# Grid graph convolution, causal phase attention and capacity-limited expert routing

A Trainium2 kernel in raw Bass, and a series of changes to it. Each change is traced through the code, then its result is given.

The kernel handles 16 batch entries as 8 pairs in a software pipeline: each `step(p, q, r)` embeds and graph-convolves pair p, runs causal attention with sine phase features on pair q = p - 1, and routes pair r = p - 2 to experts. PE does the products and transposes into PSUM banks A, X, S and R. ACT and DVE empty these banks, and Pool pads the queries and scatters `rows` to expert slots in DRAM, from which a later phase runs the experts. Ordering is by hand: `filled` and `drained` count the uses of each bank, named semaphores such as `xn_ready`, `xn2_ready`, `exp_ready` and `slots_ready` count results per pair, and DVE's `done`/`settle` order its own dependent instructions. The buffer `phk_tok` serves both as `xn2` for pair r and as the transposed key phases of pair q.

## The inputs

The reference program's inputs, by name, type and shape:

~~~text
x: float32 [16, 3, 224, 224]
txt: float32 [16, 512, 64]
L0_tok_W_embed: float32 [192, 64]
L0_tok_b_embed: float32 [64]
L0_tok_W_gcn: float32 [3, 64, 64]
L0_tok_b_gcn: float32 [3, 64]
L0_tok_W_out: float32 [64, 64]
L0_tok_b_out: float32 [64]
L0_tok_edge_index: int32 [2, 3024]
L0_attn_kw1: float32 [64, 64]
L0_attn_kb1: float32 [64]
L0_attn_kw2: float32 [32, 64]
L0_attn_kb2: float32 [32]
L0_attn_qw1: float32 [64, 64]
L0_attn_qb1: float32 [64]
L0_attn_qw2: float32 [32, 64]
L0_attn_qb2: float32 [32]
L0_attn_vw: float32 [64, 64]
L0_attn_vb: float32 [64]
L0_ffn_gate_w: float32 [64, 8]
L0_ffn_gate_b: float32 [8]
L0_ffn_w1: float32 [8, 64, 256]
L0_ffn_b1: float32 [8, 256]
L0_ffn_w2: float32 [8, 256, 64]
L0_ffn_b2: float32 [8, 64]
~~~

## The kernel

This version passes the check below. Parts that the changes do not touch are left out, as marked.

~~~python
import concourse.bass as bass
from concourse import mybir
from contextlib import ExitStack
F32 = mybir.dt.float32
F16 = mybir.dt.float16
I32 = mybir.dt.int32
ALU = mybir.AluOpType
ACT = mybir.ActivationFunctionType
AX = mybir.AxisListType
P = 128
BATCH = 16
PAIRS = BATCH // 2
D = 64
GRID = 28
PATCH = 8
CHANNELS = 3
SIDE = GRID * PATCH
NODES = GRID * GRID
TEXT = 512
L = NODES + TEXT
EDGES = 2 * 2 * GRID * (GRID - 1)
LAYERS = 3
PHASES = 32
EXPERTS = 8
HIDDEN = 256
TOKENS = BATCH * L
CAPACITY = -(-5 * TOKENS // (4 * EXPERTS))
LN_EPS = 1e-5
RSQRT_SEED = float(0x5F3759DF)
PI = 3.141592653589793
NODE_CHUNK, NODE_CHUNKS = 112, NODES // 112
TEXT_CHUNK, TEXT_CHUNKS = 128, TEXT // 128
CHUNKS = NODE_CHUNKS + TEXT_CHUNKS
ROWS = 2 * CHUNKS
GROUPS = [(0, 4, 112, 0), (4, 7, 112, 448), (7, 11, 128, 784)]
SCORE_FILLS = [(0, 1), (2, 3), (4, 5), (6,), (7, 8), (9, 10)]
EDGE_P = 126
EDGE_CHUNKS = EDGES // EDGE_P
EDGE_UNROLL = 4
ROW = 132
ROW_H, ROW_PRB, ROW_TOK = D, 2 * D, 2 * D + 1
NOWHERE = 1 << 20
TILE = 120
TILES = CAPACITY // TILE
STEP_TILES = 3
STEPS = TILES // STEP_TILES
STEP_COLS = STEP_TILES * TILE
EXPERT_PAIRS = EXPERTS // 2
SLOTS = 3
TURNS = STEPS // SLOTS
TOK_USES = ["embed", "hw0", "agg0", "hw1", "agg1", "hw2", "agg2", "out"]
ATT_USES = ["xnT", "q1", "k1", "v", "q2", "k2", "xn2T", "kT", "kv", "out"]
WEIGHT_LOADS = 12 + 2 * (LAYERS + 4 + 4 + 1 + 6 + 4 + 3)
ZEROED = 6
BASE = {0: 8 * PAIRS, 1: 8 * PAIRS, 2: 10 * PAIRS, 3: 10 * PAIRS, 4: 10 * PAIRS, 5: 3 * PAIRS, 7: 2 * PAIRS}
LOOP_STEPS = 125
FFN_LOOP_STEPS = 21
_widths = [("ident", P), ("causal", P), ("position", NODES), ("nodes", NODES), ("rnorm", CHUNKS),
           ("expert_less_8", EXPERTS), ("slot_base", EXPERTS), ("carry", EXPERTS * ROWS), ("token", ROWS),
           ("fold", 1), ("sin_scale", 1), ("sin_bias", 1), ("block_start", NODE_CHUNKS)]
CONST = {}
_at = 0
# ... lines 63 to 65 left out
CONST_COLS = _at
def first_token(chunk):
    return chunk * NODE_CHUNK if chunk < NODE_CHUNKS else NODES + (chunk - NODE_CHUNKS) * TEXT_CHUNK
def tokens_in(chunk):
    return NODE_CHUNK if chunk < NODE_CHUNKS else TEXT_CHUNK
# ... lines 71 to 79 left out
def wait_apart(eng, sem, value, waits):
    eng.wait_ge(sem, value)
    eng.sem_inc(waits, 1)
# ... lines 83 to 85 left out
    def done(self, ins):
        self.n += 1
        ins.then_inc(self.sem, 1)
    def settle(self):
        self.eng.wait_ge(self.sem, self.base + self.n)
    def begin(self, base):
        self.base, self.n = base, 0
def build(nc, d):
    ctx = ExitStack()
    with ctx:
        def sb(name, shape, dt=F32):
            return ctx.enter_context(nc.sbuf_tensor("sb_" + name, shape, dt))
        def sem(name):
            return ctx.enter_context(nc.semaphore(name))
        slots = nc.dram_tensor("expert_slots", [EXPERTS * CAPACITY, ROW], F32, kind="Internal").ap()
        out = d["out"].rearrange("b l d -> (b l) d")
        const = sb("const", [P, CONST_COLS])
        def cst(name, p=P):
            return const[0:p, CONST[name][0]:CONST[name][1]]
        causal16 = sb("causal16", [P, P], F16)
# ... lines 106 to 125 left out
        h0 = sb("h0", [P, CHUNKS, 2, D])
        xn = sb("xn", [P, CHUNKS, 2, D])
        xnT = sb("xnT", [P, L])
        h1q, h1k = sb("h1q", [P, L]), sb("h1k", [P, L])
        tq, tk = sb("tq", [P, L]), sb("tk", [P, L])
        phq, phk = sb("phq", [P, L]), sb("phk", [P, L])
        phq_pad = sb("phq_pad", [P, 2, L])
        phk_tok = sb("phk_tok", [P, CHUNKS, P])
        xn2 = phk_tok
        v_pad = sb("v_pad", [P, CHUNKS, 4, D])
        state = sb("state", [P, CHUNKS, P])
        h1 = sb("h1", [P, ROWS, D])
        masked = sb("masked", [P, 3, 4, P])
        rows = sb("rows", [P, ROWS, ROW])
        small = sb("small", [P, 24, ROWS])
        stats = sb("stats", [P, ROWS, 6])
        route = sb("route", [P, 8, ROWS * EXPERTS])
        onehot16 = sb("onehot16", [P, ROWS * EXPERTS], F16)
        base = sb("base", [P, EXPERTS])
        slot_idx = sb("slot_idx", [P, ROWS], I32)
# ... lines 146 to 176 left out
        TB, HB, YB = 7, [0, 1, 2, 3], [4, 5]
        bank = [ctx.enter_context(nc.psum_tensor(f"bank{i}", [P, 512], F32)) for i in range(8)]
        A, X, S, R = [0, 1], [2, 3, 4], [5, 6], 7
# ... lines 180 to 199 left out
        adj_ready = sem("adj_ready")
        xn_ready = sem("xn_ready")
        folded = sem("folded")
        phq_ready = sem("phq_ready")
        phk_ready = sem("phk_ready")
        phq_padded = sem("phq_padded")
        xn2_ready = sem("xn2_ready")
        h0_kept = sem("h0_kept")
        h1_in_rows = sem("h1_in_rows")
        shifted_ready = sem("shifted_ready")
        exp_ready = sem("exp_ready")
        onehot_ready = sem("onehot_ready")
        slots_ready = sem("slots_ready")
        rows_scattered = sem("rows_scattered")
        h1_written = sem("h1_written")
        rows_free = sem("rows_free")
        expert_xn_loaded = [sem(f"expert_xn_loaded{u}") for u in range(SLOTS)]
        rows_loaded = [sem(f"rows_loaded{u}") for u in range(SLOTS)]
        y_ready = sem("y_ready")
        y_scattered = [sem(f"y_scattered{u}") for u in range(SLOTS)]
        pool_steps = sem("pool_steps")
        pool_waits, dve_waits = sem("pool_waits"), sem("dve_waits")
        block = ctx.enter_context(nc.Block())
        def att_fill(q, use):
            if use == "xn2T":
                if isinstance(q, int) and q == PAIRS - 1:
# ... lines 226 to 230 left out
            return q * len(ATT_USES) + at
        def att_filled(eng, q, use, g):
            eng.wait_ge(filled[X[g]], att_fill(q, use) + 1)
        def att_free(eng, q, use, g):
            eng.wait_ge(drained[X[g]], att_fill(q, use) + 1)
        def att_drained(eng, q, use, g):
            eng.wait_ge(drained[X[g]], att_fill(q, use) + 2)
        def tok_filled(eng, p, use, h):
            eng.wait_ge(filled[A[h]], p * len(TOK_USES) + TOK_USES.index(use) + 1)
        def tok_free(eng, p, use, h):
            eng.wait_ge(drained[A[h]], p * len(TOK_USES) + TOK_USES.index(use) + 1)
        def score_filled(eng, q, f):
            eng.wait_ge(filled[S[f % 2]], q * 3 + f // 2 + 1)
        def score_free(eng, q, f):
            eng.wait_ge(drained[S[f % 2]], q * 3 + f // 2 + 1)
        def score_drained(eng, q, f):
            eng.wait_ge(drained[S[f % 2]], q * 3 + f // 2 + 2)
        def route_filled(eng, r, use):
            eng.wait_ge(filled[R], r * 2 + use + 1)
        def route_free(eng, r, use):
            eng.wait_ge(drained[R], r * 2 + use + 1)
        def route_drained(eng, r, use):
            eng.wait_ge(drained[R], r * 2 + use + 2)
        def score_view(f, n):
            return bank[S[f % 2]][0:n, :].rearrange("p (k n) -> p k n", n=P)[:, :, 0:n]
        HALVES = [(0, 4, 0, 448), (4, 7, 448, 336)]
        @block.sync
        def _(sp):
# ... lines 259 to 268 left out
            for b in range(2):
# ... lines 270 to 280 left out
                for i, v in enumerate(cols):
                    sp.dma_start(bias[half, i:i + 1], v.unsqueeze(1)).then_inc(weights_loaded, 16)
                for i, name in ((6, "qb2"), (7, "kb2")):
                    for r in range(2):
                        at = b * D + r * PHASES
                        sp.dma_start(bias[at:at + PHASES, i:i + 1], d[name].unsqueeze(1)).then_inc(weights_loaded, 16)
                for tile, name in ((out_b, "b_out"), (v_b, "vb"), (gate_b, "gate_b")):
                    sp.dma_start(tile[:, b, :], d[name].partition_broadcast(P)).then_inc(weights_loaded, 16)
            sp.wait_ge(blank_ready, 1)
            for e in range(EXPERTS):
                for h in range(2):
                    n = CAPACITY // 2
                    part = slots[e * CAPACITY + h * n:e * CAPACITY + (h + 1) * n, :]
                    sp.dma_start(part.rearrange("(p n) r -> p n r", p=60), blank).then_inc(blank_written, 16)
            for e in range(EXPERTS):
                at = D * (e % 2)
# ... lines 297 to 311 left out
            def load_text(p):
                for b in range(2):
                    src = d["txt"][bass.ds(p * 2 + b, 1)].rearrange("o (t p) d -> p (o t) d", p=TEXT_CHUNK)
                    sp.dma_start(h0[:, NODE_CHUNKS:, b, :], src).then_inc(text_loaded, 16)
            def store_h1(q):
                for b in range(2):
                    dst = d["out"][bass.ds(q * 2 + b, 1)]
                    src = rows[:, :, ROW_H:ROW_H + D].rearrange("p (c b) d -> p c b d", b=2)[:, :, b, :]
                    sp.dma_start(dst[:, 0:NODES].rearrange("o (c p) d -> p (o c) d", p=NODE_CHUNK),
                                 src[0:NODE_CHUNK, 0:NODE_CHUNKS]).then_inc(h1_written, 16)
                    sp.dma_start(dst[:, NODES:L].rearrange("o (c p) d -> p (o c) d", p=TEXT_CHUNK),
                                 src[:, NODE_CHUNKS:]).then_inc(h1_written, 16)
            load_image(0)
            sp.wait_ge(zeroed, 2)
# ... lines 326 to 328 left out
            def turn(p, r):
# ... lines 330 to 334 left out
                if r is not None:
                    sp.wait_ge(slots_ready, r + 1)
                    sp.wait_ge(h1_in_rows, r + 1)
                    store_h1(r)
            turn(1, None)
# ... lines 340 to 342 left out
            for r in (PAIRS - 2, PAIRS - 1):
                sp.wait_ge(slots_ready, r + 1)
                sp.wait_ge(h1_in_rows, r + 1)
                store_h1(r)
            sp.wait_ge(rows_scattered, PAIRS * ROWS * 16)
            def expert_tiles(step, v):
                ep, i, u = step
# ... lines 350 to 382 left out
        def _(pool):
# ... lines 384 to 395 left out
            pool.memset(v_pad[:, :, :, :].rearrange("p a b c -> p (a b c)"), 0.0).then_inc(zeroed, 1)
            pool.memset(rows[:, :, :].rearrange("p a b -> p (a b)"), 0.0).then_inc(zeroed, 1)
            def pad_queries(q):
                for g, (c0, c1, n, t0) in enumerate(GROUPS):
                    w = (c1 - c0) * n
                    wait_apart(pool, phq_ready, 3 * q + g + 1, pool_waits)
                    for b in range(2):
                        half = slice(b * D, b * D + D)
                        ins = pool.tensor_scalar(phq_pad[half, b, t0:t0 + w], phq[half, t0:t0 + w], 1.0, 0.0,
                                                 ALU.mult, ALU.add)
                        ins.then_inc(phq_padded, 1)
                wait_apart(pool, phq_padded, 6 * q + 6, pool_waits)
            def scatter_rows(q):
                pool.wait_ge(slots_ready, q + 1)
                wait_apart(pool, h1_in_rows, q + 1, pool_waits)
                for r in range(ROWS):
                    n = tokens_in(r // 2)
                    pool.indirect_dma_start(
                        slots, bass.IndirectOffsetOnAxis(ap=slot_idx[0:n, r:r + 1], axis=0), rows[0:n, r, :], None,
                        bounds_check=EXPERTS * CAPACITY - 1, oob_is_err=False).then_inc(rows_scattered, 16)
            pool.wait_ge(zeroed, ZEROED)
            pool.wait_ge(blank_written, 2 * 16 * EXPERTS)
            pool.sem_inc(rows_free, 1)
            def route_rows(r):
                scatter_rows(r)
                pool.wait_ge(rows_scattered, (r + 1) * ROWS * 16)
                pool.wait_ge(h1_written, (r + 1) * 4 * 16)
                pool.sem_inc(rows_free, 1)
# ... lines 424 to 429 left out
            with pool.Fori(0, EXPERT_PAIRS * TURNS) as m:
                for u in range(SLOTS):
                    wait_apart(pool, y_ready, m * SLOTS + u + 1, pool_waits)
                    for v in range(2):
                        for n in range(STEP_TILES):
# ... lines 435 to 442 left out
        def _(act):
            def copy_tok_hw(p, l):
                for h, (s0, s1, _, _) in enumerate(HALVES):
                    tok_filled(act, p, f"hw{l}", h)
                    act.activation(hw[:, s0:s1, :],
                                   bank[A[h]][0:NODE_CHUNK, 0:(s1 - s0) * P].rearrange("p (s n) -> p s n", n=P),
                                   ACT.Copy).then_inc(drained[A[h]], 1)
            def att_columns(q, use, dst, func, col):
                for g, (c0, c1, n, t0) in enumerate(GROUPS):
                    w = (c1 - c0) * n
                    att_filled(act, q, use, g)
                    b = {} if col is None else {"bias": bias[:, col:col + 1]}
                    act.activation(dst[:, t0:t0 + w], bank[X[g]][:, 0:w], func, **b).then_inc(drained[X[g]], 1)
            def sines(q, src, dst, first, ready):
                for g, (c0, c1, n, t0) in enumerate(GROUPS):
                    w = (c1 - c0) * n
                    act.wait_ge(folded, 6 * q + first + g + 1)
                    act.activation(dst[:, t0:t0 + w], src[:, t0:t0 + w], ACT.Sin, bias=cst("sin_bias"),
                                   scale=cst("sin_scale")).then_inc(ready, 1)
            def step(p, q, r):
                if q is not None:
                    act.activation(junk[0][:, :], cst("sin_bias"), ACT.Silu)
                    att_columns(q, "xnT", xnT, ACT.Copy, None)
                    att_columns(q, "q1", h1q, ACT.Tanh, 4)
                    att_columns(q, "k1", h1k, ACT.Tanh, 5)
                if p is not None:
                    copy_tok_hw(p, 0)
                if q is not None:
                    att_columns(q, "q2", tq, ACT.Tanh, 6)
                    att_columns(q, "k2", tk, ACT.Tanh, 7)
                if r is not None:
                    act.wait_ge(rows_free, r + 1)
                    act.wait_ge(xn2_ready, 3 * r + 3)
                    act.activation(rows[:, :, 0:D], xn2[:, :, :].rearrange("p c (b d) -> p (c b) d", d=D), ACT.Copy)
                    att_columns(r, "xn2T", xnT, ACT.Copy, None)
                if p is not None:
                    copy_tok_hw(p, 1)
                if q is not None:
                    sines(q, tk, phk, 3, phk_ready)
                    sines(q, tq, phq, 0, phq_ready)
                if r is not None:
                    act.wait_ge(shifted_ready, r + 1)
                    act.activation(route[:, 1, :], route[:, 0, :], ACT.Exp).then_inc(exp_ready, 1)
                if q is not None:
                    for g, (c0, c1, n, _) in enumerate(GROUPS):
                        att_filled(act, q, "kT", g)
                        act.activation(phk_tok[0:n, c0:c1, :],
                                       bank[X[g]][0:n, 0:(c1 - c0) * P].rearrange("p (c n) -> p c n", n=P),
                                       ACT.Copy).then_inc(drained[X[g]], 1)
                if r is not None:
                    act.activation(rows[:, :, ROW_H:ROW_H + D], h1[:, :, :], ACT.Copy).then_inc(h1_in_rows, 1)
                if p is not None:
                    copy_tok_hw(p, 2)
                if q is not None:
                    if r is not None:
                        act.wait_ge(h1_in_rows, r + 1)
                    act.activation(h1[:, :, :], h0[:, :, :, :].rearrange("p c b d -> p (c b) d"), ACT.Copy)\
                        .then_inc(h0_kept, 1)
            act.wait_ge(consts_loaded, 16)
            act.wait_ge(weights_loaded, WEIGHT_LOADS * 16)
            step(0, None, None)
            step(1, 0, None)
            with act.Fori(2, PAIRS) as it:
                step(it, it - 1, it - 2)
            step(None, PAIRS - 1, PAIRS - 2)
            step(None, None, PAIRS - 1)
            def copy_columns(step):
                act.wait_ge(filled[TB], BASE[TB] + number(step) + 1)
                act.activation(xT[step[2]], bank[TB][:, 0:STEP_COLS], ACT.Copy).then_inc(drained[TB], 1)
            def relu_hidden(step):
                for v, h in ((0, 0), (0, 1), (1, 0)):
                    b = HB[2 * v + h]
                    act.wait_ge(filled[b], BASE[b] + number(step) + 1)
                    act.activation(mid[step[2]][:, v, h, :], bank[b][:, 0:STEP_COLS], ACT.Relu,
                                   bias=b1_col[:, 2 * step[0] + v, h:h + 1]).then_inc(drained[b], 1)
            def expert_step(step):
                if later(step, 2):
                    copy_columns(later(step, 2))
                if later(step, 1):
                    relu_hidden(later(step, 1))
            act.wait_ge(expert_w_loaded, EXPERTS * 4 * 16)
            copy_columns((0, 0, 0))
            copy_columns((0, 0, 1))
# ... lines 526 to 533 left out
        def _(pe):
# ... lines 535 to 569 left out
            def embed(p):
                pe.wait_ge(image_loaded, (p + 1) * 12 * 16)
                for h in range(2):
                    tok_free(pe, p, "embed", h)
                    g0, g1 = ((0, 16), (16, 28))[h]
                    for m in range(4):
                        ins = pe.matmul(bank[A[h]][:, 0:(g1 - g0) * GRID], embed_w[:, m, :],
                                        image[:, g0:g1, 2 * m:SIDE:PATCH], start=(m == 0), stop=(m == 3))
                    ins.then_inc(filled[A[h]], 1)
            def node_products(p, use, w):
                for h, (s0, s1, _, _) in enumerate(HALVES):
                    tok_free(pe, p, use, h)
                    for s in range(s0, s1):
                        ins = pe.matmul(bank[A[h]][0:NODE_CHUNK, (s - s0) * P:(s - s0 + 1) * P],
                                        hT[:, s * NODE_CHUNK:(s + 1) * NODE_CHUNK], w, start=True, stop=True)
                    ins.then_inc(filled[A[h]], 1)
            def aggregate(p, l, h, banded):
                if h == 0:
                    for k in range(2):
                        tok_free(pe, p, f"agg{l}", k)
                d0, d1, n0, w = HALVES[h]
                if banded:
                    for d in range(d0, d1):
                        near = range(max(d - 1, 0), min(d + 2, NODE_CHUNKS))
                        for s in near:
                            ins = pe.matmul(bank[A[h]][:, (d - d0) * NODE_CHUNK:(d - d0 + 1) * NODE_CHUNK], hw[:, s, :],
                                            adj[:, s, d * NODE_CHUNK:(d + 1) * NODE_CHUNK],
                                            start=(s == near[0]), stop=(s == near[-1]))
                else:
                    for s in range(NODE_CHUNKS):
                        ins = pe.matmul(bank[A[h]][:, 0:w], hw[:, s, :], adj[:, s, n0:n0 + w],
                                        start=(s == 0), stop=(s == NODE_CHUNKS - 1))
                ins.then_inc(filled[A[h]], 1)
            def turn_tokens(q, use, src, ready):
                for g, (c0, c1, n, _) in enumerate(GROUPS):
                    pe.wait_ge(ready, 3 * q + g + 1)
                    att_free(pe, q, use, g)
                    for c in range(c0, c1):
                        ins = pe.transpose(bank[X[g]][:, (c - c0) * n:(c - c0 + 1) * n], src(c, n),
                                           cst("ident")[0:n, 0:n])
                    ins.then_inc(filled[X[g]], 1)
            def project(q, use, w, src):
                for g, (c0, c1, n, t0) in enumerate(GROUPS):
                    cols = (c1 - c0) * n
                    att_free(pe, q, use, g)
                    ins = pe.matmul(bank[X[g]][:, 0:cols], w[:, :], src[:, t0:t0 + cols], start=True, stop=True)
                    ins.then_inc(filled[X[g]], 1)
            def values(q):
# ... lines 618 to 640 left out
            def scores(q, f):
                score_free(pe, q, f)
                g = 0 if f < 2 else 1 if f < 4 else 2
                pe.wait_ge(phq_padded, 6 * q + 2 * g + 2)
                for j, c in enumerate(SCORE_FILLS[f]):
                    t, n = first_token(c), tokens_in(c)
                    ins = pe.matmul(score_view(f, n)[:, 2 * j:2 * j + 2, :], phk[:, t:t + n],
                                    phq_pad[:, :, t:t + n], start=True, stop=True)
                ins.then_inc(filled[S[f % 2]], 1)
            def retrieve(q, f):
                score_drained(pe, q, f)
                for j, c in enumerate(SCORE_FILLS[f]):
                    t, n = first_token(c), tokens_in(c)
                    g = [i for i, G in enumerate(GROUPS) if G[0] <= c < G[1]][0]
                    c0, c1 = GROUPS[g][0:2]
                    if c == c0:
                        att_free(pe, q, "out", g)
                    o = bank[X[g]][0:n, (c - c0) * P:(c - c0 + 1) * P]
                    if c:
                        pe.matmul(o, phq[:, t:t + n], state[:, c, :], start=True, stop=False)
                    for b in range(2):
                        ins = pe.matmul(o, masked[0:n, f % 3, 2 * j + b, 0:n], v_pad[0:n, c, 2 * b:2 * b + 2, :],
                                        start=(c == 0 and b == 0), stop=(b == 1))
                    if c == c1 - 1:
                        ins.then_inc(filled[X[g]], 1)
# ... lines 666 to 674 left out
            def counts(q):
                route_free(pe, q, 1)
                pe.wait_ge(onehot_ready, q + 1)
                nodes, all_cols = NODE_CHUNKS * 2 * EXPERTS, ROWS * EXPERTS
                for k, lhs in enumerate((causal16, ones16)):
                    for n, lo, hi in ((NODE_CHUNK, 0, nodes), (TEXT_CHUNK, nodes, all_cols)):
                        ins = pe.matmul(bank[R][:, k * all_cols + lo:k * all_cols + hi], lhs[0:n, :],
                                        onehot16[0:n, lo:hi], start=True, stop=True)
                ins.then_inc(filled[R], 1)
            def step(p, q, r, banded):
                if p is not None:
                    embed(p)
                if q is not None:
                    turn_tokens(q, "xnT", lambda c, n: xn[0:n, c, :, :].rearrange("p b d -> p (b d)"),
                                xn_ready)
                    project(q, "q1", q1_w, xnT)
                    project(q, "k1", k1_w, xnT)
                if p is not None:
                    node_products(p, "hw0", gcn_w[:, 0, :])
                if q is not None:
                    values(q)
                    project(q, "q2", q2_w, h1q)
                    project(q, "k2", k2_w, h1k)
                if p is not None:
                    aggregate(p, 0, 0, banded)
                    aggregate(p, 0, 1, banded)
                if r is not None:
                    turn_tokens(r, "xn2T", lambda c, n: xn2[0:n, c, :], xn2_ready)
                if p is not None:
                    node_products(p, "hw1", gcn_w[:, 1, :])
                if r is not None:
                    gates(r)
                if q is not None:
                    key_rows(q)
                if p is not None:
                    aggregate(p, 1, 0, banded)
                    aggregate(p, 1, 1, banded)
                if q is not None:
                    key_values(q)
                if p is not None:
                    node_products(p, "hw2", gcn_w[:, 2, :])
                if q is not None:
                    scores(q, 0)
                    scores(q, 1)
                if p is not None:
                    aggregate(p, 2, 0, banded)
                if r is not None:
                    counts(r)
                if p is not None:
                    aggregate(p, 2, 1, banded)
                if q is not None:
                    retrieve(q, 0)
                    scores(q, 2)
                if p is not None:
                    node_products(p, "out", out_w[:, :])
                if q is not None:
                    for f in range(1, 6):
                        retrieve(q, f)
                        if f + 2 < 6:
                            scores(q, f + 2)
# ... lines 735 to 798 left out
        def _(dve):
# ... lines 800 to 836 left out
            def rsqrt(y, v, vh, t):
                done(dve.tensor_scalar(vh, v, -0.5, None, ALU.mult))
                done(dve.tensor_scalar(y.bitcast(I32), v.bitcast(I32), -0.5, RSQRT_SEED, ALU.mult, ALU.add))
                settle()
                for _ in range(3):
                    done(dve.tensor_tensor(t, y, y, ALU.mult))
                    settle()
                    done(dve.tensor_tensor(t, t, vh, ALU.mult))
                    settle()
                    done(dve.scalar_tensor_tensor(y, t, 1.5, y, ALU.add, ALU.mult))
                    settle()
# ... lines 848 to 879 left out
            dve.wait_ge(weights_loaded, WEIGHT_LOADS * 16)
            done(dve.tensor_scalar(pos_b[:, :], cst("position"), bias[:, 0:1], None, ALU.add))
            dve.wait_ge(zeroed, ZEROED)
            dve.wait_ge(adj_ready, 1)
            settle()
            for b in range(8):
                dve.sem_inc(drained[b], 1)
            def row_stats(src, r0, r1):
                for r in range(r0, r1):
                    done(dve.bn_stats(stats[:, r, :], src[:, r, :]))
            def layer_norm(src, dst, ready):
                settle()
                me, mo, se, so = (stats[:, :, k] for k in (1, 4, 2, 5))
                mean, dm, var, t, y, vh = (small[:, k, :] for k in range(6))
                done(dve.tensor_tensor(mean, me, mo, ALU.add))
                done(dve.tensor_tensor(dm, me, mo, ALU.subtract))
                done(dve.tensor_tensor(var, se, so, ALU.add))
                settle()
                done(dve.tensor_scalar(mean, mean, 0.5, None, ALU.mult))
                done(dve.tensor_tensor(dm, dm, dm, ALU.mult))
                done(dve.tensor_scalar(var, var, 1.0 / D, LN_EPS, ALU.mult, ALU.add))
                settle()
                wide = mean.unsqueeze(2).to_broadcast([P, ROWS, D])
                done(dve.tensor_tensor(dst, src, wide, ALU.subtract))
                done(dve.scalar_tensor_tensor(var, dm, 0.25, var, ALU.mult, ALU.add))
                settle()
                rsqrt(y, var, vh, t)
                for c0, c1, _, _ in GROUPS:
                    part = slice(2 * c0, 2 * c1)
                    dve.tensor_tensor(dst[:, part, :], dst[:, part, :],
                                      y[:, part].unsqueeze(2).to_broadcast([P, 2 * (c1 - c0), D]), ALU.mult)\
                        .then_inc(ready, 1)
            h0_rows = h0[:, :, :, :].rearrange("p c b d -> p (c b) d")
            xn2_rows = xn2[:, :, :].rearrange("p c (b d) -> p (c b) d", d=D)
            xn_rows = xn[:, :, :, :].rearrange("p c b d -> p (c b) d")
            def store_embedding(p):
                for h, (_, _, n0, w) in enumerate(HALVES):
                    tok_filled(dve, p, "embed", h)
                    dve.tensor_tensor(hT[:, n0:n0 + w], bank[A[h]][:, 0:w], pos_b[:, n0:n0 + w], ALU.add)\
                        .then_inc(drained[A[h]], 1)
            def relu_nodes(p, l):
                for h, (_, _, n0, w) in enumerate(HALVES):
                    tok_filled(dve, p, f"agg{l}", h)
                    dve.tensor_scalar(hT[:, n0:n0 + w], bank[A[h]][:, 0:w], bias[:, l + 1:l + 2], 0.0,
                                      ALU.add, ALU.max).then_inc(drained[A[h]], 1)
# ... lines 925 to 941 left out
            def store_values(q):
                for g, (c0, c1, n, _) in enumerate(GROUPS):
                    att_filled(dve, q, "v", g)
                    dve.tensor_tensor(v_pad[0:n, c0:c1, 0:4:3, :],
                                      bank[X[g]][0:n, 0:(c1 - c0) * P].rearrange("p (c b d) -> p c b d", b=2, d=D),
                                      v_b[0:n].unsqueeze(1).to_broadcast([n, c1 - c0, 2, D]),
                                      ALU.add).then_inc(drained[X[g]], 1)
            def fold(q, use, t):
                for g, (c0, c1, n, t0) in enumerate(GROUPS):
                    w = (c1 - c0) * n
                    att_drained(dve, q, use, g)
                    dve.scalar_tensor_tensor(t[:, t0:t0 + w], t[:, t0:t0 + w], cst("fold"), t[:, t0:t0 + w],
                                             ALU.mult, ALU.max).then_inc(folded, 1)
            def add_states(q):
                for g, (c0, c1, _, _) in enumerate(GROUPS):
                    att_filled(dve, q, "kv", g)
                    for c in range(c0, c1):
                        at = (c - c0) * P
                        if c < CHUNKS - 1:
                            for b in range(2):
                                half = slice(b * D, b * D + D)
                                new, part = state[half, c + 1, half], bank[X[g]][half, at + b * D:at + b * D + D]
                                if c == 0:
                                    done(dve.tensor_copy(new, part))
                                else:
                                    done(dve.tensor_tensor(new, part, state[half, c, half], ALU.add))
                            settle()
                    dve.tensor_copy(junk[1][:, :], bank[X[g]][:, 0:1]).then_inc(drained[X[g]], 1)
            def mask_scores(q, f):
                score_filled(dve, q, f)
                n, k = tokens_in(SCORE_FILLS[f][0]), 2 * len(SCORE_FILLS[f])
                dve.tensor_tensor(masked[0:n, f % 3, 0:k, 0:n], score_view(f, n)[:, 0:k, :],
                                  cst("causal", n)[:, 0:n].unsqueeze(1).to_broadcast([n, k, n]), ALU.mult)\
                    .then_inc(drained[S[f % 2]], 1)
            def add_retrieved(q, g):
                c0, c1, n, _ = GROUPS[g]
                att_filled(dve, q, "out", g)
                dve.wait_ge(h0_kept, q + 1)
                for c in range(c0, c1):
                    ins = dve.scalar_tensor_tensor(
                        h1[0:n, 2 * c:2 * c + 2, :],
                        bank[X[g]][0:n, (c - c0) * P:(c - c0 + 1) * P].rearrange("p (b d) -> p b d", b=2),
                        cst("rnorm", n)[:, c:c + 1], h1[0:n, 2 * c:2 * c + 2, :], ALU.mult, ALU.add)
                ins.then_inc(drained[X[g]], 1)
            def norm_h1(r):
                for g in range(3):
                    att_drained(dve, r, "out", g)
                row_stats(h1, 0, ROWS)
                layer_norm(h1[:, :, :], xn2_rows, xn2_ready)
            def by_expert(k):
                return route[:, k, :].rearrange("p (r e) -> p r e", e=EXPERTS)
            def wide(x):
                return x.unsqueeze(2).to_broadcast([P, ROWS, EXPERTS])
            def wide_e(x):
                return x.unsqueeze(1).to_broadcast([P, ROWS, EXPERTS])
            def shift_logits(q):
                route_filled(dve, q, 0)
                for n, c0, c1 in ((NODE_CHUNK, 0, NODE_CHUNKS), (TEXT_CHUNK, NODE_CHUNKS, CHUNKS)):
                    ins = dve.tensor_tensor(route[0:n, 2, 16 * c0:16 * c1].rearrange("p (c k) -> p c k", k=16),
                                            bank[R][0:n, 16 * c0:16 * c1].rearrange("p (c k) -> p c k", k=16),
                                            gate_b[0:n].rearrange("p b e -> p (b e)").unsqueeze(1)
                                            .to_broadcast([n, c1 - c0, 16]), ALU.add)
                    if c0:
                        ins.then_inc(drained[R], 1)
                    else:
                        done(ins)
                route_drained(dve, q, 0)
                settle()
                done(dve.tensor_reduce(small[:, 6, :], by_expert(2), AX.X, ALU.max))
                settle()
                dve.tensor_tensor(by_expert(0), by_expert(2), wide(small[:, 6, :]), ALU.subtract).then_inc(shifted_ready, 1)
            def choose(q):
                dve.wait_ge(exp_ready, q + 1)
                total, inv, prb, idx = (small[:, k, :] for k in (7, 8, 9, 10))
                done(dve.tensor_reduce(total, by_expert(1), AX.X, ALU.add))
                settle()
                done(dve.reciprocal(inv, total))
                settle()
                done(dve.tensor_tensor(by_expert(2), by_expert(1), wide(inv), ALU.mult))
                settle()
                done(dve.tensor_reduce(prb, by_expert(2), AX.X, ALU.max))
                settle()
                done(dve.tensor_tensor(by_expert(3), by_expert(2), wide(prb), ALU.is_ge))
                dve.wait_ge(rows_free, q + 1)
                done(dve.tensor_copy(rows[:, :, ROW_PRB], prb))
                settle()
                done(dve.tensor_tensor(by_expert(3), by_expert(3), wide_e(cst("expert_less_8")), ALU.mult))
                settle()
                done(dve.tensor_reduce(idx, by_expert(3), AX.X, ALU.min))
                settle()
                done(dve.tensor_tensor(by_expert(4), wide_e(cst("expert_less_8")), wide(idx), ALU.is_equal))
                settle()
                dve.tensor_copy(onehot16[:, :], route[:, 4, :]).then_inc(onehot_ready, 1)
            def place(q):
                route_filled(dve, q, 1)
                n = ROWS * EXPERTS
                order = "p (c b e) -> p e b c"
                done(dve.tensor_copy(route[:, 5, :].rearrange("p (e b c) -> p e b c", e=EXPERTS, b=2),
                                     bank[R][:, n:2 * n].rearrange(order, b=2, e=EXPERTS)))
                settle()
                done(dve.tensor_tensor_scan(route[:, 6, :], cst("carry"), route[:, 5, :], 0.0, ALU.mult, ALU.add))
                settle()
                done(dve.tensor_tensor(route[:, 5, :], route[:, 6, :], route[:, 5, :], ALU.subtract))
                settle()
                b3 = route[:, 5, :].rearrange("p (e r) -> p e r", e=EXPERTS)
                done(dve.tensor_tensor(b3, b3, base[:, :].unsqueeze(2).to_broadcast([P, EXPERTS, ROWS]), ALU.add))
                settle()
                done(dve.tensor_tensor(base[:, :], base[:, :],
                                       route[:, 6, :].rearrange("p (e r) -> p e r", e=EXPERTS)[:, :, ROWS - 1], ALU.add))
                dve.tensor_tensor(route[:, 7, :].rearrange("p (c b e) -> p c b e", b=2, e=EXPERTS)[:, :, 0, :],
                                  bank[R][:, 0:n].rearrange("p (c b e) -> p c b e", b=2, e=EXPERTS)[:, :, 0, :],
                                  route[:, 5, :].rearrange("p (e b c) -> p c b e", e=EXPERTS, b=2)[:, :, 0, :], ALU.add)
                dve.tensor_tensor(route[:, 7, :].rearrange("p (c b e) -> p c b e", b=2, e=EXPERTS)[:, :, 1, :],
                                  bank[R][:, 0:n].rearrange("p (c b e) -> p c b e", b=2, e=EXPERTS)[:, :, 1, :],
                                  route[:, 5, :].rearrange("p (e b c) -> p c b e", e=EXPERTS, b=2)[:, :, 1, :], ALU.add)\
                    .then_inc(drained[R], 1)
                route_drained(dve, q, 1)
                done(dve.tensor_scalar(route[:, 6, :], route[:, 7, :], float(CAPACITY), float(NOWHERE), ALU.is_gt, ALU.mult))
                done(dve.tensor_tensor(by_expert(7), by_expert(7), wide_e(cst("slot_base")), ALU.add))
                settle()
                done(dve.tensor_tensor(route[:, 7, :], route[:, 7, :], route[:, 6, :], ALU.add))
                settle()
                done(dve.tensor_tensor(route[:, 7, :], route[:, 7, :], route[:, 4, :], ALU.mult))
                settle()
                done(dve.tensor_reduce(small[:, 11, :], by_expert(7), AX.X, ALU.add))
                done(dve.tensor_copy(rows[:, :, ROW_TOK].bitcast(I32), cst("token")))
                settle()
                done(dve.tensor_scalar(cst("token"), cst("token"), float(2 * L), None, ALU.add))
                dve.tensor_copy(slot_idx[:, :], small[:, 11, :]).then_inc(slots_ready, 1)
                settle()
            def step(p, q, r):
                if p is not None:
                    store_embedding(p)
                if r is not None:
                    norm_h1(r)
                if q is not None:
                    store_values(q)
                    fold(q, "q2", tq)
                    fold(q, "k2", tk)
                if p is not None:
                    relu_nodes(p, 0)
                if r is not None:
                    shift_logits(r)
                if p is not None:
                    relu_nodes(p, 1)
                if r is not None:
                    choose(r)
                if q is not None:
                    add_states(q)
                if q is not None:
                    mask_scores(q, 0)
                    mask_scores(q, 1)
                if p is not None:
                    relu_nodes(p, 2)
                if r is not None:
                    place(r)
                if q is not None:
                    mask_scores(q, 2)
                if p is not None:
                    store_nodes(p)
                    text_stats(p)
                if q is not None:
                    mask_scores(q, 3)
                    add_retrieved(q, 0)
                    mask_scores(q, 4)
                    mask_scores(q, 5)
                if p is not None:
                    node_stats(p)
                if q is not None:
                    add_retrieved(q, 1)
                    add_retrieved(q, 2)
                if p is not None:
                    layer_norm(h0_rows, xn_rows, xn_ready)
            step(0, None, None)
            step(1, 0, None)
            total = steps.n
            with dve.Fori(2, PAIRS) as it:
                steps.begin((it - 2) * LOOP_STEPS + total)
                step(it, it - 1, it - 2)
                assert steps.n == LOOP_STEPS, steps.n
            steps.begin(total + (PAIRS - 2) * LOOP_STEPS)
            step(None, PAIRS - 1, PAIRS - 2)
            step(None, None, PAIRS - 1)
# ... lines 1125 to 1183 left out
def constants():
# ... lines 1185 to 1202 left out
    put("token", np.repeat(first, 2)[None] + np.tile([0, L], CHUNKS)[None] + p[:, None])
# ... lines 1204 to 1209 left out
def kernel(**inputs):
# ... lines 1211 to 1225 left out
    d = {n: nc.dram_tensor("in_" + n, a.shape, mybir.dt.from_np(a.dtype), kind="ExternalInput").ap()
         for n, a in arrays.items()}
    d["out"] = nc.dram_tensor("out_rows", (BATCH, L, D), F32, kind="ExternalOutput").ap()
# ... lines 1229 to 1232 left out
~~~

## The check

Each version is built for the chip and then run in the instruction-level simulator with its race detector on. The run must end, and the outputs must be finite and agree with the reference within bounds. A version can fail by a data race (a PSUM bank conflict among them), a semaphore race, a deadlock, NaN or inf, wrong values, a read of memory that it has not written, or a refusal by the build. The simulator fills memory that was never written with NaN and refuses most reads of bytes that still belong to an earlier tile.

## Change 1, to the kernel above

~~~diff
--- before.py
+++ after.py
@@ -131,7 +131,7 @@
         phq, phk = sb("phq", [P, L]), sb("phk", [P, L])
         phq_pad = sb("phq_pad", [P, 2, L])
         phk_tok = sb("phk_tok", [P, CHUNKS, P])
-        xn2 = phk_tok
+        xn2 = xn[:, :, :, :].rearrange("p c b d -> p c (b d)")
         v_pad = sb("v_pad", [P, CHUNKS, 4, D])
         state = sb("state", [P, CHUNKS, P])
         h1 = sb("h1", [P, ROWS, D])
@@ -205,7 +205,7 @@
         phq_padded = sem("phq_padded")
         xn2_ready = sem("xn2_ready")
         h0_kept = sem("h0_kept")
-        h1_in_rows = sem("h1_in_rows")
+        h1_in_rows, norm_in_rows = sem("h1_in_rows"), sem("norm_in_rows")
         shifted_ready = sem("shifted_ready")
         exp_ready = sem("exp_ready")
         onehot_ready = sem("onehot_ready")
@@ -407,7 +407,8 @@
                 wait_apart(pool, phq_padded, 6 * q + 6, pool_waits)
             def scatter_rows(q):
                 pool.wait_ge(slots_ready, q + 1)
-                wait_apart(pool, h1_in_rows, q + 1, pool_waits)
+                pool.wait_ge(h1_in_rows, q + 1)
+                wait_apart(pool, norm_in_rows, q + 1, pool_waits)
                 for r in range(ROWS):
                     n = tokens_in(r // 2)
                     pool.indirect_dma_start(
@@ -471,9 +472,6 @@
                     att_columns(q, "q2", tq, ACT.Tanh, 6)
                     att_columns(q, "k2", tk, ACT.Tanh, 7)
                 if r is not None:
-                    act.wait_ge(rows_free, r + 1)
-                    act.wait_ge(xn2_ready, 3 * r + 3)
-                    act.activation(rows[:, :, 0:D], xn2[:, :, :].rearrange("p c (b d) -> p (c b) d", d=D), ACT.Copy)
                     att_columns(r, "xn2T", xnT, ACT.Copy, None)
                 if p is not None:
                     copy_tok_hw(p, 1)
@@ -489,15 +487,20 @@
                         act.activation(phk_tok[0:n, c0:c1, :],
                                        bank[X[g]][0:n, 0:(c1 - c0) * P].rearrange("p (c n) -> p c n", n=P),
                                        ACT.Copy).then_inc(drained[X[g]], 1)
+                if p is not None:
+                    copy_tok_hw(p, 2)
                 if r is not None:
+                    act.wait_ge(rows_free, r + 1)
                     act.activation(rows[:, :, ROW_H:ROW_H + D], h1[:, :, :], ACT.Copy).then_inc(h1_in_rows, 1)
-                if p is not None:
-                    copy_tok_hw(p, 2)
                 if q is not None:
                     if r is not None:
                         act.wait_ge(h1_in_rows, r + 1)
                     act.activation(h1[:, :, :], h0[:, :, :, :].rearrange("p c b d -> p (c b) d"), ACT.Copy)\
                         .then_inc(h0_kept, 1)
+                if r is not None:
+                    act.wait_ge(xn2_ready, 3 * r + 3)
+                    act.activation(rows[:, :, 0:D], xn[:, :, :, :].rearrange("p c b d -> p (c b) d"), ACT.Copy)\
+                        .then_inc(norm_in_rows, 1)
             act.wait_ge(consts_loaded, 16)
             act.wait_ge(weights_loaded, WEIGHT_LOADS * 16)
             step(0, None, None)
@@ -887,7 +890,7 @@
             def row_stats(src, r0, r1):
                 for r in range(r0, r1):
                     done(dve.bn_stats(stats[:, r, :], src[:, r, :]))
-            def layer_norm(src, dst, ready):
+            def layer_norm(src, dst, ready, between=None):
                 settle()
                 me, mo, se, so = (stats[:, :, k] for k in (1, 4, 2, 5))
                 mean, dm, var, t, y, vh = (small[:, k, :] for k in range(6))
@@ -903,6 +906,8 @@
                 done(dve.tensor_tensor(dst, src, wide, ALU.subtract))
                 done(dve.scalar_tensor_tensor(var, dm, 0.25, var, ALU.mult, ALU.add))
                 settle()
+                if between:
+                    between()
                 rsqrt(y, var, vh, t)
                 for c0, c1, _, _ in GROUPS:
                     part = slice(2 * c0, 2 * c1)
@@ -910,7 +915,6 @@
                                       y[:, part].unsqueeze(2).to_broadcast([P, 2 * (c1 - c0), D]), ALU.mult)\
                         .then_inc(ready, 1)
             h0_rows = h0[:, :, :, :].rearrange("p c b d -> p (c b) d")
-            xn2_rows = xn2[:, :, :].rearrange("p c (b d) -> p (c b) d", d=D)
             xn_rows = xn[:, :, :, :].rearrange("p c b d -> p (c b) d")
             def store_embedding(p):
                 for h, (_, _, n0, w) in enumerate(HALVES):
@@ -983,11 +987,10 @@
                         bank[X[g]][0:n, (c - c0) * P:(c - c0 + 1) * P].rearrange("p (b d) -> p b d", b=2),
                         cst("rnorm", n)[:, c:c + 1], h1[0:n, 2 * c:2 * c + 2, :], ALU.mult, ALU.add)
                 ins.then_inc(drained[X[g]], 1)
-            def norm_h1(r):
+            def h1_stats(r):
                 for g in range(3):
                     att_drained(dve, r, "out", g)
                 row_stats(h1, 0, ROWS)
-                layer_norm(h1[:, :, :], xn2_rows, xn2_ready)
             def by_expert(k):
                 return route[:, k, :].rearrange("p (r e) -> p r e", e=EXPERTS)
             def wide(x):
@@ -1073,10 +1076,16 @@
                 if p is not None:
                     store_embedding(p)
                 if r is not None:
-                    norm_h1(r)
+                    h1_stats(r)
                 if q is not None:
                     store_values(q)
+                if r is not None:
+                    if q is not None:
+                        att_filled(dve, q, "xnT", 2)
+                    layer_norm(h1[:, :, :], xn_rows, xn2_ready, q is not None and (lambda: fold(q, "q2", tq)))
+                elif q is not None:
                     fold(q, "q2", tq)
+                if q is not None:
                     fold(q, "k2", tk)
                 if p is not None:
                     relu_nodes(p, 0)
@@ -1093,8 +1102,6 @@
                     mask_scores(q, 1)
                 if p is not None:
                     relu_nodes(p, 2)
-                if r is not None:
-                    place(r)
                 if q is not None:
                     mask_scores(q, 2)
                 if p is not None:
@@ -1111,7 +1118,11 @@
                     add_retrieved(q, 1)
                     add_retrieved(q, 2)
                 if p is not None:
+                    if r is not None:
+                        dve.wait_ge(norm_in_rows, r + 1)
                     layer_norm(h0_rows, xn_rows, xn_ready)
+                if r is not None:
+                    place(r)
             step(0, None, None)
             step(1, 0, None)
             total = steps.n
~~~

The change makes xn2 a view of xn, copies it into rows at the end of ACT's step under norm_in_rows, runs fold inside layer_norm, and moves place(r) to the end of DVE's step. Two things are to be checked: whether every layer_norm write of xn follows the previous pair's copy into rows, and whether every wait on slots_ready and rows_free can be met.

`xn` is now written by both `layer_norm` calls on DVE: from `h0_rows` for pair p and from `h1` for pair r. ACT's copy of `xn` into `rows` is the last instruction of its step and increments `norm_in_rows`. In a step with both p and r, `dve.wait_ge(norm_in_rows, r + 1)` puts the `h0_rows` write after that copy, and the next step's `h1` write follows it.

DVE's `step(None, PAIRS - 1, PAIRS - 2)` has no p. It writes `xn` for pair 6 and never waits for `norm_in_rows` at 7. `step(None, None, PAIRS - 1)` has no q, so `att_filled(dve, q, "xnT", 2)` is skipped too, and `h1_stats` waits only for `drained[X[g]]`, which `add_retrieved` on DVE raised. The newest ACT work DVE has awaited is `h0_kept` at 8, one instruction before ACT's copy for pair 6. Pair 7's `ALU.subtract` is thus unordered against that read of `xn`.

`place(r)` raises `slots_ready` to r + 1 at the end of the step, after which `route_rows(r)` raises `rows_free` to r + 2. `choose` and ACT need that value only for pair r + 1, so these waits can be met.

Verdict: it fails with a data race.

Result: the version failed with a data race.

~~~text
RaceCondition: Single-core race (core 0)
WRITE(sb_xn) without proper synchronization with prior op READ(sb_xn) which is Activation instruction #298, but this WRITE is only synchronized with Activation instructions through #297.
Prior Instruction I-1399 : ACT Activation wait:S[xn2_ready]>=21 out=[dt.float32@sb_rows_set:[[2904, 128], [132, 22], [1, 64]]] in=[dt.float32@sb_xn_set:[[1408, 128], [1, 1408]], 0, 1, 0] func=ActivationFunctionType.Copy  update:S[norm_in_rows]++1
Current Instruction I-5891 : DVE TensorTensor wait:S[dve_steps]>=1007 out=[dt.float32@sb_xn_set:[[1408, 128], [1, 1408]]] in=[dt.float32@sb_h1_set:[[1408, 128], [1, 1408]], dt.float32@sb_small_set:[[528, 128], [1, 22], [0, 64]]] op=AluOpType.subtract  update:S[dve_steps]++1
~~~

## Change 2, to the kernel above

~~~diff
--- before.py
+++ after.py
@@ -472,7 +472,7 @@
                     att_columns(q, "k2", tk, ACT.Tanh, 7)
                 if r is not None:
                     act.wait_ge(rows_free, r + 1)
-                    act.wait_ge(xn2_ready, 3 * r + 3)
+                    act.wait_ge(xn2_ready, r + 1)
                     act.activation(rows[:, :, 0:D], xn2[:, :, :].rearrange("p c (b d) -> p (c b) d", d=D), ACT.Copy)
                     att_columns(r, "xn2T", xnT, ACT.Copy, None)
                 if p is not None:
~~~

The change lowers the count of xn2_ready for which ACT waits before it copies xn2 into rows, from 3 * r + 3 to r + 1. Two things are to be checked: whether xn2_ready at r + 1 means that layer_norm has written every group of xn2 for pair r, and whether any other wait already passed by ACT orders the copy after those writes.

`layer_norm` ends in a loop over the three entries of `GROUPS`, and each multiply carries `.then_inc(ready, 1)`. `xn2_ready` therefore stands at 3r before pair r and at 3r + 3 after it. ACT now asks for r + 1. For r = 0 that is the first group alone. For r of 1 or more, r + 1 does not exceed 3r, so earlier pairs satisfy it: pair 7 asks for 8 when pairs 0 to 6 have already given 21.

While q is not None, ACT first passes `att_columns(q, "q2", tq, ACT.Tanh, 6)`, whose bank had to be freed by `store_values(q)`, which DVE issues after `norm_h1(r)`. In `step(None, None, PAIRS - 1)` that chain is missing. The only other wait before the copy is `rows_free` at 8. Pool gives it after `slots_ready` at 7, which comes from `place(6)`, and DVE issues `place(6)` before `add_retrieved` and `norm_h1` of pair 7.

So ACT reads all of `xn2`, which is `phk_tok`, with nothing ordering the read after pair 7's three multiplies.

Verdict: it fails with a data race.

Result: the version failed with a data race.

~~~text
RaceCondition: Single-core race (core 0)
READ(sb_phk_tok) without proper synchronization with prior op WRITE(sb_phk_tok) which is DVE instruction #1569, but this READ is only synchronized with DVE instructions through #1510.
Prior Instruction I-5906 : DVE TensorTensor out=[dt.float32@sb_phk_tok_set+896:[[1408, 128], [1, 512]]] in=[dt.float32@sb_phk_tok_set+896:[[1408, 128], [1, 512]], dt.float32@sb_small_set+102:[[528, 128], [1, 8], [0, 64]]] op=AluOpType.mult  update:S[xn2_ready]++1
Current Instruction I-1394 : ACT Activation wait:S[xn2_ready]>=8 out=[dt.float32@sb_rows_set:[[2904, 128], [132, 22], [1, 64]]] in=[dt.float32@sb_phk_tok_set:[[1408, 128], [1, 1408]], 0, 1, 0] func=ActivationFunctionType.Copy 
~~~

## Change 3, to the kernel above

~~~diff
--- before.py
+++ after.py
@@ -53,7 +53,7 @@
 WEIGHT_LOADS = 12 + 2 * (LAYERS + 4 + 4 + 1 + 6 + 4 + 3)
 ZEROED = 6
 BASE = {0: 8 * PAIRS, 1: 8 * PAIRS, 2: 10 * PAIRS, 3: 10 * PAIRS, 4: 10 * PAIRS, 5: 3 * PAIRS, 7: 2 * PAIRS}
-LOOP_STEPS = 125
+LOOP_STEPS = 128
 FFN_LOOP_STEPS = 21
 _widths = [("ident", P), ("causal", P), ("position", NODES), ("nodes", NODES), ("rnorm", CHUNKS),
            ("expert_less_8", EXPERTS), ("slot_base", EXPERTS), ("carry", EXPERTS * ROWS), ("token", ROWS),
@@ -472,7 +472,7 @@
                     att_columns(q, "k2", tk, ACT.Tanh, 7)
                 if r is not None:
                     act.wait_ge(rows_free, r + 1)
-                    act.wait_ge(xn2_ready, 3 * r + 3)
+                    act.wait_ge(xn2_ready, r + 1)
                     act.activation(rows[:, :, 0:D], xn2[:, :, :].rearrange("p c (b d) -> p (c b) d", d=D), ACT.Copy)
                     att_columns(r, "xn2T", xnT, ACT.Copy, None)
                 if p is not None:
@@ -480,15 +480,14 @@
                 if q is not None:
                     sines(q, tk, phk, 3, phk_ready)
                     sines(q, tq, phq, 0, phq_ready)
-                if r is not None:
-                    act.wait_ge(shifted_ready, r + 1)
-                    act.activation(route[:, 1, :], route[:, 0, :], ACT.Exp).then_inc(exp_ready, 1)
-                if q is not None:
                     for g, (c0, c1, n, _) in enumerate(GROUPS):
                         att_filled(act, q, "kT", g)
                         act.activation(phk_tok[0:n, c0:c1, :],
                                        bank[X[g]][0:n, 0:(c1 - c0) * P].rearrange("p (c n) -> p c n", n=P),
                                        ACT.Copy).then_inc(drained[X[g]], 1)
+                if r is not None:
+                    act.wait_ge(shifted_ready, r + 1)
+                    act.activation(route[:, 1, :], route[:, 0, :], ACT.Exp).then_inc(exp_ready, 1)
                 if r is not None:
                     act.activation(rows[:, :, ROW_H:ROW_H + D], h1[:, :, :], ACT.Copy).then_inc(h1_in_rows, 1)
                 if p is not None:
@@ -600,9 +599,8 @@
                         ins = pe.matmul(bank[A[h]][:, 0:w], hw[:, s, :], adj[:, s, n0:n0 + w],
                                         start=(s == 0), stop=(s == NODE_CHUNKS - 1))
                 ins.then_inc(filled[A[h]], 1)
-            def turn_tokens(q, use, src, ready):
+            def turn_tokens(q, use, src):
                 for g, (c0, c1, n, _) in enumerate(GROUPS):
-                    pe.wait_ge(ready, 3 * q + g + 1)
                     att_free(pe, q, use, g)
                     for c in range(c0, c1):
                         ins = pe.transpose(bank[X[g]][:, (c - c0) * n:(c - c0 + 1) * n], src(c, n),
@@ -685,8 +683,8 @@
                 if p is not None:
                     embed(p)
                 if q is not None:
-                    turn_tokens(q, "xnT", lambda c, n: xn[0:n, c, :, :].rearrange("p b d -> p (b d)"),
-                                xn_ready)
+                    pe.wait_ge(xn_ready, q + 1)
+                    turn_tokens(q, "xnT", lambda c, n: xn[0:n, c, :, :].rearrange("p b d -> p (b d)"))
                     project(q, "q1", q1_w, xnT)
                     project(q, "k1", k1_w, xnT)
                 if p is not None:
@@ -699,7 +697,8 @@
                     aggregate(p, 0, 0, banded)
                     aggregate(p, 0, 1, banded)
                 if r is not None:
-                    turn_tokens(r, "xn2T", lambda c, n: xn2[0:n, c, :], xn2_ready)
+                    pe.wait_ge(xn2_ready, r + 1)
+                    turn_tokens(r, "xn2T", lambda c, n: xn2[0:n, c, :])
                 if p is not None:
                     node_products(p, "hw1", gcn_w[:, 1, :])
                 if r is not None:
@@ -718,10 +717,9 @@
                     scores(q, 1)
                 if p is not None:
                     aggregate(p, 2, 0, banded)
+                    aggregate(p, 2, 1, banded)
                 if r is not None:
                     counts(r)
-                if p is not None:
-                    aggregate(p, 2, 1, banded)
                 if q is not None:
                     retrieve(q, 0)
                     scores(q, 2)
@@ -976,13 +974,13 @@
             def add_retrieved(q, g):
                 c0, c1, n, _ = GROUPS[g]
                 att_filled(dve, q, "out", g)
+                done(dve.tensor_tensor(xn2[0:n, c0:c1, :],
+                                       bank[X[g]][0:n, 0:(c1 - c0) * P].rearrange("p (c n) -> p c n", n=P),
+                                       cst("rnorm", n)[:, c0:c1].unsqueeze(2).to_broadcast([n, c1 - c0, P]), ALU.mult))
+                settle()
                 dve.wait_ge(h0_kept, q + 1)
-                for c in range(c0, c1):
-                    ins = dve.scalar_tensor_tensor(
-                        h1[0:n, 2 * c:2 * c + 2, :],
-                        bank[X[g]][0:n, (c - c0) * P:(c - c0 + 1) * P].rearrange("p (b d) -> p b d", b=2),
-                        cst("rnorm", n)[:, c:c + 1], h1[0:n, 2 * c:2 * c + 2, :], ALU.mult, ALU.add)
-                ins.then_inc(drained[X[g]], 1)
+                dve.tensor_tensor(h1[0:n, 2 * c0:2 * c1, :], xn2_rows[0:n, 2 * c0:2 * c1, :],
+                                  h1[0:n, 2 * c0:2 * c1, :], ALU.add).then_inc(drained[X[g]], 1)
             def norm_h1(r):
                 for g in range(3):
                     att_drained(dve, r, "out", g)
@@ -1084,10 +1082,10 @@
                     shift_logits(r)
                 if p is not None:
                     relu_nodes(p, 1)
+                if q is not None:
+                    add_states(q)
                 if r is not None:
                     choose(r)
-                if q is not None:
-                    add_states(q)
                 if q is not None:
                     mask_scores(q, 0)
                     mask_scores(q, 1)
~~~

The change waits for xn_ready and xn2_ready once per pair, sends add_retrieved's product through xn2, and reorders Exp, add_states and the last aggregate. Two things are to be checked: whether xn_ready at q + 1 and xn2_ready at r + 1 are reached only after layer_norm has written all groups, and whether key_values has finished reading phk_tok when add_retrieved writes xn2.

`layer_norm` still loops over `GROUPS`, so pair q raises `xn_ready` to 3q + 1, 3q + 2 and 3q + 3, one step per multiply. The wait for 3 * q + g + 1 inside `turn_tokens` is gone, and one `pe.wait_ge(xn_ready, q + 1)` stands before the call. In PE's step with p = 1 and q = 0 it asks for 1, which the first multiply gives; that multiply covers chunks 0 to 3. For g = 1 PE then waits only for a free X bank, and `dve.sem_inc(drained[b], 1)` gave that at the start. It transposes chunks 4 to 6 of `xn`, unordered against DVE's second multiply on them.

`pe.wait_ge(xn2_ready, r + 1)` and ACT's wait ask for too little in the same way, but they need a pair r and first run in the step with p = 2, q = 1 and r = 0, after pair 0's `xnT`.

For `phk_tok`, DVE runs `add_states(q)` before `add_retrieved(q, g)`, and it waits for the "kv" fill of all three X banks. Matmuls complete in program order, so `key_values` has finished reading and that place holds. The read of `xn` does not.

Verdict: it fails with a data race.

Result: the version failed with a data race.

~~~text
RaceCondition: Single-core race (core 0)
READ(sb_xn) without proper synchronization with prior op WRITE(sb_xn) which is DVE instruction #243, but this READ is only synchronized with DVE instructions through #242.
Prior Instruction I-4986 : DVE TensorTensor out=[dt.float32@sb_xn_set+512:[[1408, 128], [1, 384]]] in=[dt.float32@sb_xn_set+512:[[1408, 128], [1, 384]], dt.float32@sb_small_set+96:[[528, 128], [1, 6], [0, 64]]] op=AluOpType.mult  update:S[xn_ready]++1
Current Instruction I-2071 :  PE Matmult wait:S[drained_bank3]>=1 out=[dt.float32@bank3_set:[[512, 128], [1, 112]]] in=[dt.float32@sb_const_set:[[2059, 112], [1, 112]], dt.float32@sb_xn_set+512:[[1408, 112], [1, 128]]] start_tensor_calc=True stop_tensor_calc=True is_transpose=True tile_size=(128, 128) tile_position=(0, 0) 
  Fil
~~~

## Change 4, to the kernel above

~~~diff
--- before.py
+++ after.py
@@ -53,7 +53,7 @@
 WEIGHT_LOADS = 12 + 2 * (LAYERS + 4 + 4 + 1 + 6 + 4 + 3)
 ZEROED = 6
 BASE = {0: 8 * PAIRS, 1: 8 * PAIRS, 2: 10 * PAIRS, 3: 10 * PAIRS, 4: 10 * PAIRS, 5: 3 * PAIRS, 7: 2 * PAIRS}
-LOOP_STEPS = 125
+LOOP_STEPS = 128
 FFN_LOOP_STEPS = 21
 _widths = [("ident", P), ("causal", P), ("position", NODES), ("nodes", NODES), ("rnorm", CHUNKS),
            ("expert_less_8", EXPERTS), ("slot_base", EXPERTS), ("carry", EXPERTS * ROWS), ("token", ROWS),
@@ -472,7 +472,7 @@
                     att_columns(q, "k2", tk, ACT.Tanh, 7)
                 if r is not None:
                     act.wait_ge(rows_free, r + 1)
-                    act.wait_ge(xn2_ready, 3 * r + 3)
+                    act.wait_ge(xn2_ready, r + 1)
                     act.activation(rows[:, :, 0:D], xn2[:, :, :].rearrange("p c (b d) -> p (c b) d", d=D), ACT.Copy)
                     att_columns(r, "xn2T", xnT, ACT.Copy, None)
                 if p is not None:
@@ -480,15 +480,14 @@
                 if q is not None:
                     sines(q, tk, phk, 3, phk_ready)
                     sines(q, tq, phq, 0, phq_ready)
-                if r is not None:
-                    act.wait_ge(shifted_ready, r + 1)
-                    act.activation(route[:, 1, :], route[:, 0, :], ACT.Exp).then_inc(exp_ready, 1)
-                if q is not None:
                     for g, (c0, c1, n, _) in enumerate(GROUPS):
                         att_filled(act, q, "kT", g)
                         act.activation(phk_tok[0:n, c0:c1, :],
                                        bank[X[g]][0:n, 0:(c1 - c0) * P].rearrange("p (c n) -> p c n", n=P),
                                        ACT.Copy).then_inc(drained[X[g]], 1)
+                if r is not None:
+                    act.wait_ge(shifted_ready, r + 1)
+                    act.activation(route[:, 1, :], route[:, 0, :], ACT.Exp).then_inc(exp_ready, 1)
                 if r is not None:
                     act.activation(rows[:, :, ROW_H:ROW_H + D], h1[:, :, :], ACT.Copy).then_inc(h1_in_rows, 1)
                 if p is not None:
@@ -600,9 +599,8 @@
                         ins = pe.matmul(bank[A[h]][:, 0:w], hw[:, s, :], adj[:, s, n0:n0 + w],
                                         start=(s == 0), stop=(s == NODE_CHUNKS - 1))
                 ins.then_inc(filled[A[h]], 1)
-            def turn_tokens(q, use, src, ready):
+            def turn_tokens(q, use, src):
                 for g, (c0, c1, n, _) in enumerate(GROUPS):
-                    pe.wait_ge(ready, 3 * q + g + 1)
                     att_free(pe, q, use, g)
                     for c in range(c0, c1):
                         ins = pe.transpose(bank[X[g]][:, (c - c0) * n:(c - c0 + 1) * n], src(c, n),
@@ -685,8 +683,8 @@
                 if p is not None:
                     embed(p)
                 if q is not None:
-                    turn_tokens(q, "xnT", lambda c, n: xn[0:n, c, :, :].rearrange("p b d -> p (b d)"),
-                                xn_ready)
+                    pe.wait_ge(xn_ready, q + 1)
+                    turn_tokens(q, "xnT", lambda c, n: xn[0:n, c, :, :].rearrange("p b d -> p (b d)"))
                     project(q, "q1", q1_w, xnT)
                     project(q, "k1", k1_w, xnT)
                 if p is not None:
@@ -699,7 +697,8 @@
                     aggregate(p, 0, 0, banded)
                     aggregate(p, 0, 1, banded)
                 if r is not None:
-                    turn_tokens(r, "xn2T", lambda c, n: xn2[0:n, c, :], xn2_ready)
+                    pe.wait_ge(xn2_ready, r + 1)
+                    turn_tokens(r, "xn2T", lambda c, n: xn2[0:n, c, :])
                 if p is not None:
                     node_products(p, "hw1", gcn_w[:, 1, :])
                 if r is not None:
@@ -904,11 +903,7 @@
                 done(dve.scalar_tensor_tensor(var, dm, 0.25, var, ALU.mult, ALU.add))
                 settle()
                 rsqrt(y, var, vh, t)
-                for c0, c1, _, _ in GROUPS:
-                    part = slice(2 * c0, 2 * c1)
-                    dve.tensor_tensor(dst[:, part, :], dst[:, part, :],
-                                      y[:, part].unsqueeze(2).to_broadcast([P, 2 * (c1 - c0), D]), ALU.mult)\
-                        .then_inc(ready, 1)
+                dve.tensor_tensor(dst, dst, y.unsqueeze(2).to_broadcast([P, ROWS, D]), ALU.mult).then_inc(ready, 1)
             h0_rows = h0[:, :, :, :].rearrange("p c b d -> p (c b) d")
             xn2_rows = xn2[:, :, :].rearrange("p c (b d) -> p (c b) d", d=D)
             xn_rows = xn[:, :, :, :].rearrange("p c b d -> p (c b) d")
@@ -976,13 +971,13 @@
             def add_retrieved(q, g):
                 c0, c1, n, _ = GROUPS[g]
                 att_filled(dve, q, "out", g)
+                done(dve.tensor_tensor(xn2[0:n, c0:c1, :],
+                                       bank[X[g]][0:n, 0:(c1 - c0) * P].rearrange("p (c n) -> p c n", n=P),
+                                       cst("rnorm", n)[:, c0:c1].unsqueeze(2).to_broadcast([n, c1 - c0, P]), ALU.mult))
+                settle()
                 dve.wait_ge(h0_kept, q + 1)
-                for c in range(c0, c1):
-                    ins = dve.scalar_tensor_tensor(
-                        h1[0:n, 2 * c:2 * c + 2, :],
-                        bank[X[g]][0:n, (c - c0) * P:(c - c0 + 1) * P].rearrange("p (b d) -> p b d", b=2),
-                        cst("rnorm", n)[:, c:c + 1], h1[0:n, 2 * c:2 * c + 2, :], ALU.mult, ALU.add)
-                ins.then_inc(drained[X[g]], 1)
+                dve.tensor_tensor(h1[0:n, 2 * c0:2 * c1, :], xn2_rows[0:n, 2 * c0:2 * c1, :],
+                                  h1[0:n, 2 * c0:2 * c1, :], ALU.add).then_inc(drained[X[g]], 1)
             def norm_h1(r):
                 for g in range(3):
                     att_drained(dve, r, "out", g)
@@ -1084,10 +1079,10 @@
                     shift_logits(r)
                 if p is not None:
                     relu_nodes(p, 1)
+                if q is not None:
+                    add_states(q)
                 if r is not None:
                     choose(r)
-                if q is not None:
-                    add_states(q)
                 if q is not None:
                     mask_scores(q, 0)
                     mask_scores(q, 1)
~~~

The change gives layer_norm one final multiply and one increment, waits once per pair for it, sends add_retrieved's product through xn2, and reorders Exp and add_states. Two things are to be checked: whether key_values has finished reading phk_tok when add_retrieved writes xn2, and whether every wait on xn_ready and xn2_ready agrees with one increment per pair.

In DVE's step `add_states(q)` comes before every `add_retrieved(q, g)` and waits `att_filled(dve, q, "kv", g)` for all three groups. The Trainium skill's page "TensorE: Matmul & The Clock Gate" says matmuls complete in program order, so `key_values` has finished with `phk_tok` when the product is written to `xn2`. `settle()` completes that product, the only reader of the bank, before the add increments `drained[X[g]]`. `norm_h1` waits for those drains before overwriting `xn2`. The three extra `done` calls make 125 + 3 = 128, the new `LOOP_STEPS`.

`layer_norm` now has one multiply over [P, ROWS, D] and one increment, so each semaphore reads k + 1 after pair k. PE waits for `xn_ready` at q + 1 and `xn2_ready` at r + 1, and ACT for `xn2_ready` at r + 1. Each value comes only from that pair's complete multiply.

The reordering closes no circle. The kT copies now precede Exp on ACT, Exp needs `shift_logits(r)`, which precedes `add_states(q)` on DVE, and PE issues `key_values(q)` before `counts(r)`.

Verdict: it passes the check.

Result: the version passed the check.

## Change 5, on top of change 4

~~~diff
--- before.py
+++ after.py
@@ -717,10 +717,9 @@
                     scores(q, 1)
                 if p is not None:
                     aggregate(p, 2, 0, banded)
+                    aggregate(p, 2, 1, banded)
                 if r is not None:
                     counts(r)
-                if p is not None:
-                    aggregate(p, 2, 1, banded)
                 if q is not None:
                     retrieve(q, 0)
                     scores(q, 2)
~~~

The change moves PE's call aggregate(p, 2, 1, banded) ahead of counts(r), directly after aggregate(p, 2, 0, banded). Two things are to be checked: whether the second aggregate finds hw complete and bank A[1] free through waits that need nothing from counts(r), and whether filled[A[1]] and filled[R] still reach the counts that relu_nodes(p, 2) and place(r) await without a cycle.

`aggregate` waits only when h is 0: there it takes `tok_free(p, "agg2", k)` for both A banks. "agg2" has index 6 in `TOK_USES`, so each wait asks for `drained[A[k]]` at 8p + 7: the initial increment, eight per earlier pair, and pair p's six uses through "hw2". ACT's `copy_tok_hw(p, 2)` gives the sixth for both halves. So before the first aggregate runs, `hw` is complete and A[1] is free. In the version it starts from, these waits already stood ahead of `counts(r)`; the second aggregate adds none.

`counts` writes `bank[R]`, so the order of uses in A[1] is unchanged and "agg2" still brings `filled[A[1]]` to 8p + 7 for `relu_nodes(p, 2)`. In R, `gates(r)` makes fill 2r + 1 and `counts(r)` makes 2r + 2, the value `place(r)` awaits.

`counts(r)` needs `onehot_ready` at r + 1 from `choose(r)`, which DVE issues before `relu_nodes(p, 2)`. DVE's `mask_scores(q, 0)` and `mask_scores(q, 1)` need scores that PE issues ahead of both aggregates. DVE then meets `relu_nodes(p, 2)` and `place(r)` in the order in which PE fills their banks, so no circle closes.

Verdict: it passes the check.

Result: the version passed the check.
